# A change to a kernel

A Trainium2 kernel in raw Bass. Each change is traced through the code before it is run; then its result is given, and at the end why.

## The inputs

The reference program's inputs, by name, type and shape:

~~~text
L0_attn_hidden_states: float32 [1, 2048, 512]
L0_attn_q_w: float32 [512, 512]
L0_attn_q_b: float32 [512]
L0_attn_k_w: float32 [512, 512]
L0_attn_k_b: float32 [512]
L0_attn_v_w: float32 [512, 512]
L0_attn_v_b: float32 [512]
L0_attn_o_w: float32 [512, 512]
L0_attn_o_b: float32 [512]
L0_ffn_sw1: float32 [256, 512]
L0_ffn_swg: float32 [256, 512]
L0_ffn_sw2: float32 [512, 256]
L0_ffn_rw1: float32 [16, 256, 128]
L0_ffn_rwg: float32 [16, 256, 128]
L0_ffn_rw2: float32 [16, 128, 256]
L0_ffn_Wg: float32 [16, 512]
L0_ffn_Wdown: float32 [128, 512]
L0_ffn_Wup: float32 [512, 128]
L0_ffn_biases: float32 [16]
L1_attn_w_qkv: float32 [512, 1536]
L1_attn_w_out: float32 [512, 512]
L1_attn_q_gamma: float32 [32]
L1_attn_k_gamma: float32 [32]
L1_ffn_w_router: float32 [512]
L1_ffn_wq: float32 [512, 2048]
L1_ffn_bq: float32 [2048]
L1_ffn_wk: float32 [512, 1024]
L1_ffn_bk: float32 [1024]
L1_ffn_wv: float32 [512, 1024]
L1_ffn_bv: float32 [1024]
L1_ffn_wo: float32 [2048, 512]
L1_ffn_w_gate: float32 [512, 2048]
L1_ffn_w_up: float32 [512, 2048]
L1_ffn_w_down: float32 [2048, 512]
L1_ffn_ln1_w: float32 [512]
L1_ffn_ln2_w: float32 [512]
~~~

## The kernel

This version passes the check below. Parts that the changes do not touch are left out, as marked.

~~~python
# ... lines 1 to 4 stand in the diff
P = 128
F32 = mybir.dt.float32
F32R = mybir.dt.float32r
BF16 = mybir.dt.bfloat16
U32 = mybir.dt.uint32
I32 = mybir.dt.int32
ALU = mybir.AluOpType
ACT = mybir.ActivationFunctionType
AX = mybir.AxisListType.X
T = 2048
D = 512
NT = T // P
NC = D // P
TB = 512
NB = T // TB
BT = TB // P
BANK = 512
# ... lines 22 to 28 left out
SEL = T // 8
NS = SEL // P
NHQ, NHK, HDF = 16, 8, 128
INTER = 2048
# ... lines 33 to 41 left out
def mm3(pe, out, parts, start=True, stop=True, **kw):
    last = None
    for n, ((ah, al), (bh, bl)) in enumerate(parts):
        end = n == len(parts) - 1
        pe.matmul(out, ah, bh, start=start and n == 0, stop=False, **kw)
        pe.matmul(out, ah, bl, start=False, stop=False, **kw)
        last = pe.matmul(out, al, bh, start=False, stop=stop and end, **kw)
    return last
def mm32(pe, out, parts, start=True, stop=True, **kw):
    last = None
    for n, (a, b) in enumerate(parts):
        last = pe.matmul(out, a, b, start=start and n == 0, stop=stop and n == len(parts) - 1, **kw)
    return last
class Memory:
    def __init__(self, nc, stack, tag=""):
        self.nc, self.stack, self.tag = nc, stack, tag
    def sb(self, name, shape, dt=F32):
        return self.stack.enter_context(self.nc.sbuf_tensor(self.tag + name, shape, dt))
    def far(self, name, shape, dt=F32):
# ... lines 61 to 63 left out
def stage_constants(nc, G, first_loads):
    zeroed, made, blocks = G.sem("const_zeroed"), G.sem("const_made"), G.sem("const_blocks")
    with nc.Block() as block:
# ... lines 67 to 70 left out
        def _(pool):
# ... lines 72 to 78 left out
            pool.affine_select(out=G.upper[:, :], in_=G.upper[:, :], compare_op=ALU.is_ge, fill=NEG,
                               base=0, pattern=[[1, P]], channel_multiplier=-1).then_inc(made, 1)
            pool.affine_select(out=G.lower[:, :], in_=G.lower[:, :], compare_op=ALU.is_ge, fill=NEG,
                               base=0, pattern=[[-1, P]], channel_multiplier=1).then_inc(made, 1)
            pool.affine_select(out=G.strict[:, :], in_=G.strict[:, :], compare_op=ALU.is_gt, fill=0.0,
# ... lines 84 to 96 left out
class SplitWeights:
    def __init__(self, G, M, tag, jobs, cols=1024, ring=2, stage=None, first=0, held=0):
# ... lines 99 to 102 left out
        for hi, lo, src in jobs:
            chunks, n = src.shape[1], src.shape[2]
            step = max(1, min(chunks, cols // n))
            for c in range(0, chunks, step):
                part = slice(c * n, (c + step) * n)
                self.pieces.append((hi[:, part], lo[:, part], src[:, c:c + step, :]))
            self.upto.append(len(self.pieces))
        self.stage = stage or M.sb(tag + "stage", [P, ring, max(p[0].shape[1] for p in self.pieces)])
    def at(self, n):
        return self.stage[:, (n + self.first) % self.ring, 0:self.pieces[n][0].shape[1]]
    def load(self, queue, first=0, end=None):
        for n in range(first, len(self.pieces) if end is None else end):
# ... lines 115 to 117 left out
            queue.dma_start(self.at(n).rearrange("p (c n) -> p c n", c=src.shape[1]), src
                            ).then_inc(self.w_in[n % self.ring], 16)
    def high(self, act, first=0, end=None):
        for n in range(first, len(self.pieces) if end is None else end):
# ... lines 122 to 124 left out
            act.activation(hi, self.at(n), ACT.Copy).then_inc(self.w_hi, 1)
    def low(self, dve, first=0, end=None):
        for n in range(first, len(self.pieces) if end is None else end):
            hi, lo = self.pieces[n][:2]
            dve.wait_ge(self.w_hi, n + 1)
            dve.tensor_tensor(lo, self.at(n), raw(hi), ALU.subtract).then_inc(self.w_lo, 1)
# ... lines 131 to 136 left out
def stage_keys(nc, G, I, S, weights):
    x_in = G.x_in
    assert TOKEN_GROUPS[-1][1] == NT
# ... lines 140 to 149 left out
    G.wt_out = G.sem("kv_wtout")
# ... lines 151 to 156 left out
    with ExitStack() as stack:
        M = Memory(nc, stack, "kv_")
# ... lines 159 to 200 left out
        def _(pe):
# ... lines 202 to 209 left out
            def keys(t):
# ... lines 211 to 220 left out
            def values(t):
                if t >= 1:
                    pe.wait_ge(v_ready, t)
                mm3(pe, pss[V], [(x(t, c), w("v", c)) for c in range(NC)]).then_inc(v_mm, 1)
# ... lines 225 to 239 left out
            keys(0)
            transposes(1)
            keys(1)
            weights.ready(pe, 1)
            for t in range(NT):
                if t >= 2:
                    keys(t)
# ... lines 247 to 249 left out
                values(t)
# ... lines 251 to 430 left out
        G.sum_of = sum_of
# ... lines 432 to 439 left out
def stage_experts(nc, G, I, S):
# ... lines 441 to 449 left out
    with ExitStack() as stack:
        M = Memory(nc, stack, "ex_")
        xlh, xll = M.sb("xlh", [P, T], F32R), M.sb("xll", [P, T], F32R)
# ... lines 453 to 457 left out
        wb = M.sb("wb", [P, 2, T])
# ... lines 459 to 462 left out
        G.acc = acc
# ... lines 464 to 624 left out
def stage_attend0(nc, G, I):
    q_mm, e_done, r_done, qp_done, z_mm, zi_done, zs_mm, at_done, link, b_in = (
        G.sem("at_" + n) for n in ("q_mm", "e", "r", "qp", "z_mm", "zi", "zs_mm", "at", "link", "b_in"))
    n_done, nqb_done, sums_made, pair_done, second_done = (G.sem("at_" + n) for n in ("n", "nqb", "sums", "pair", "second"))
    turned, kv_hi, kv_lo, m_mm, m_hi, m_lo = (G.sem("at_" + n) for n in ("turned", "kv_hi", "kv_lo", "m_mm", "m_hi", "m_lo"))
    G.u_mm = G.sem("o0_u_mm")
    acc_hi, acc_lo = G.sem("at_acc_hi"), G.sem("at_acc_lo")
    with ExitStack() as stack:
        M = Memory(nc, stack, "at_")
# ... lines 634 to 849 left out
def stage_output0(nc, G, I, S):
# ... lines 851 to 863 left out
    with ExitStack() as stack:
        M = Memory(nc, stack, "o0_")
# ... lines 866 to 947 left out
        def _(pool):
# ... lines 949 to 964 left out
            for c in range(POOLED):
                part = slice(c * D, (c + 1) * D)
                src = G.stage[:, (PIECES + c) % NC, :]
                pool.wait_ge(k_in[c], 16)
                pool.tensor_copy(G.acch[:, part], src).then_inc(kp_high, 1)
                pool.wait_ge(kp_high, c + 1)
                pool.tensor_tensor(G.accl[:, part], src, raw(G.acch[:, part]), ALU.subtract).then_inc(kp_low, 1)
# ... lines 972 to 1102 left out
        def _(dve):
# ... lines 1104 to 1142 left out
            def key_low(c):
                dve.wait_ge(kh_done, c - POOLED + 1)
                part = slice(c * D, (c + 1) * D)
                dve.tensor_tensor(G.accl[:, part], G.stage[:, (PIECES + c) % NC, :], raw(G.acch[:, part]), ALU.subtract
# ... lines 1147 to 1187 left out
def stage_qkv(nc, G, I, S):
    names = ("q_mm", "k_mm", "v_mm", "sq", "ms", "sd", "rs", "sum", "t2", "y", "yt_mm", "hh", "hl", "v_sb", "link", "ones")
# ... lines 1190 to 1193 left out
    qk_out, v_out = ([G.lasting_sem(f"qkv_{n}{k}") for k in range(2)] for n in ("qk_out", "v_out"))
    G.qk_out, G.v_out = qk_out, v_out
    with ExitStack() as stack:
        M = Memory(nc, stack, "qkv_")
        assert nc.sbuf_base == G.acch_at
# ... lines 1199 to 1201 left out
        assert nc.sbuf_base == G.X_at
# ... lines 1203 to 1209 left out
        scores = G.kvb[0:NT, 0, :]
        vbuf = [vs[:, t % 2, :, :] for t in range(NT - 1)] + [t1[:, :, :].rearrange("p k (h d) -> p (k h) d", d=2 * HD)]
        def last_values(queue):
            queue.dma_start(S.v[:, :, NT - 1, :].rearrange("r p n -> p r n"),
                            vbuf[NT - 1].rearrange("p (r h) n -> p r (h n)", h=2)).then_inc(v_out[(NT - 1) % 2], 16)
        def store_heads(queue, t, k):
            for part, turned in enumerate((yh, yl)):
                queue.dma_start(S.qk[k, part, :, t * P:(t + 1) * P].rearrange("(g p) t -> p g t", p=P),
                                raw(turned[:, t % 2, k, :, :])).then_inc(qk_out[t % 2], 16)
        G.last_heads, G.last_values = store_heads, last_values
# ... lines 1220 to 1222 left out
        def _(sp):
            def first_pair(b):
                for k in range(2):
                    sp.wait_ge(qk_out[k], 64 * (2 * b + 2))
                cols = slice(b * TB, (b + 1) * TB)
                for dst, which in ((G.q0, 0), (G.k0, 1)):
                    for n, part in enumerate((0, which, 1 - which)):
                        sp.dma_start(raw(dst[n * HD:(n + 1) * HD, :, cols]),
                                     S.qk[which, part, 0:2 * HD, cols].rearrange("(h d) t -> d h t", h=2)
                                     ).then_inc(first_in, 16)
            def store_values(t):
                sp.wait_ge(v_sb, t + 1)
                sp.dma_start(S.v[:, :, t, :].rearrange("r p n -> p r n"),
                             vbuf[t].rearrange("p (r h) n -> p r (h n)", h=2)).then_inc(v_out[t % 2], 16)
            for t in range(NT):
# ... lines 1238 to 1243 left out
                if t == BT:
                    sp.wait_ge(score_sb, 1)
                    sp.dma_start(S.score.rearrange("(t p) -> t p", p=P), scores).then_inc(score_out, 16)
# ... lines 1247 to 1255 left out
        def _(pe):
# ... lines 1257 to 1275 left out
            def keys(t):
# ... lines 1277 to 1279 left out
            def values(t):
                wait(pe, v_sb, t - 1)
                if t == 0:
                    for c in range(NC):
                        pe.wait_ge(vwl_done, c + 1)
                        last = mm3(pe, G.ps[4], [(x(0, c), (w["v"][0][:, c * D:(c + 1) * D], w["v"][1][:, c * D:(c + 1) * D]))],
                                   start=c == 0, stop=c == NC - 1)
                    last.then_inc(v_mm, 1)
                else:
                    product(t, "v", 4 + t % 2).then_inc(v_mm, 1)
            pe.transpose(G.ps[7][0:NT, 0:P], G.score[:, :], G.ident[:, :]).then_inc(score_mm, 1)
            keys(0)
            keys(1)
            values(0)
            queries(2)
            keys(2)
            transposes(0)
            values(1)
            transposes(1)
            for t in range(3, NT):
                queries(t)
                keys(t)
                transposes(t - 1)
                if t >= 4:
                    values(t - 2)
            values(NT - 2)
            transposes(NT - 1)
            values(NT - 1)
        @block.scalar
        def _(act):
            def high(t):
                for k in range(2):
                    act.wait_ge(yt_mm, 2 * t + k + 1)
                    if t >= 2:
                        act.wait_ge(qk_out[t % 2], 64 * (t // 2))
                    act.activation(yh[:, t % 2, k, :, :], G.ps[6 + k].rearrange("p (g n) -> p g n", g=NC),
                                   ACT.Copy).then_inc(hh_done, 1)
            def squares(t, k):
                if k == 1:
                    act.wait_ge(k_mm, t + 1)
                elif t >= 2:
# ... lines 1321 to 1328 left out
            def value(t):
# ... lines 1330 to 1332 left out
                elif t >= 2:
                    act.wait_ge(v_out[t % 2], 16 * (t // 2))
# ... lines 1335 to 1337 left out
            act.activation(scores, G.ps[7][0:NT, 0:P], ACT.Copy).then_inc(score_sb, 1)
# ... lines 1339 to 1368 left out
        def _(pool):
            pool.memset(vs[:, :, :, HD:2 * HD], 1.0).then_inc(ones_done, 1)
            for t in range(NT):
# ... lines 1372 to 1378 left out
                if t == NT // 2:
                    pool.wait_ge(y_done, 2 * (t + 1))
                    pool.memset(raw(G.k0[3 * HD:3 * HD + 2, :, :]), 1.0).then_inc(ones_done, 1)
# ... lines 1382 to 1384 left out
        def _(dve):
# ... lines 1386 to 1415 left out
            def value_low(c):
                part = slice(c * D, (c + 1) * D)
                dve.wait_ge(vwh_done, c + 1)
                dve.tensor_tensor(G.wqh[:, part], G.vraw[:, c, :], raw(G.wql[:, part]), ALU.subtract).then_inc(vwl_done, 1)
# ... lines 1420 to 1435 left out
class Plan:
    def __init__(self, b):
        back = WINDOW // P
        q0, q1 = b * BT, (b + 1) * BT
        keys = [(kt, max(q0, kt), min(q1 - 1, kt + back)) for kt in range(max(0, q0 - back), q1)]
        self.keys = sorted(keys, key=lambda k: -(k[2] - k[1]))
        self.maxima = []
        for qt in range(q0, q1):
# ... lines 1444 to 1447 left out
            self.maxima.append((qt, list(zip(cuts, cuts[1:]))))
        self.chunks = 2 * sum(len(c) for _, c in self.maxima)
# ... lines 1450 to 1457 left out
def stage_attend1(nc, G, I, S):
    K3 = 3 * HD
    KM = K3 + 2
    plans = [Plan(b) for b in range(NB)]
    PAIRS = H0 // 2
    keys_before = [sum(len(p.keys) for p in plans[:b]) for b in range(NB)]
    KEYS = sum(len(p.keys) for p in plans)
    chunks_before = [sum(p.chunks for p in plans[:b]) for b in range(NB)]
    CHUNKS = sum(p.chunks for p in plans)
# ... lines 1467 to 1470 left out
    o_out = [G.sem(f"l1_o_out{k}") for k in range(2)]
    den_in, rden, rden_out, z_in, out_o_in, out_o1_in = (
        G.sem("l1_" + n) for n in ("den_in", "rden", "rden_out", "z_in", "out_o_in", "out_o1_in"))
    G.z1_in = G.sem("l1_z1_in")
    den2_in, rden2, rden2_out = (G.sem("l1_" + n) for n in ("den2_in", "rden2", "rden2_out"))
    w_in, w_hi, w_lo, on, ohi = (G.sem("l1_" + n) for n in ("w_in", "w_hi", "w_lo", "on", "ohi"))
    first_in, far_ones = G.sem("l1_first_in"), G.sem("l1_far_ones")
# ... lines 1478 to 1490 stand in the diff
        q, k = [G.q0, M.sb("q", [P, 2, T], F32R)], [G.k0, M.sb("k", [P, 2, T], F32R)]
# ... lines 1492 to 1505 stand in the diff
        G.clear_semaphores()
        block = stack.enter_context(nc.Block())
        def unit(i, u):
            par, b = (u // NB) % 2, u % NB
            pair = i * 2 + u // NB
            return par, b, pair * KEYS + keys_before[b], pair * CHUNKS + chunks_before[b], pair * NB + b
        @block.sync
        def _(sp):
            def load(pair, par, early):
# ... lines 1515 to 1517 left out
                for dst, which, sem in ((q, 0, q_in[par]), (k, 1, k_in[par])):
                    for n, part in enumerate((0, which, 1 - which)):
                        sp.dma_start(raw(dst[par][n * HD:(n + 1) * HD, :, :]),
                                     S.qk[which, part, rows, :].rearrange("(h d) t -> d h t", h=2)).then_inc(sem, 16)
# ... lines 1522 to 1535 left out
            for n in range(2):
                sp.wait_ge(G.qk_out[n], 64 * NT // 2)
                sp.wait_ge(G.v_out[n], 16 * NT // 2)
            load_values(0, 0)
            cols = slice((NB - 1) * TB, T)
            for dst, which in ((q, 0), (k, 1)):
                for n, part in enumerate((0, which, 1 - which)):
                    sp.dma_start(raw(dst[0][n * HD:(n + 1) * HD, :, cols]),
                                 S.qk[which, part, 0:2 * HD, cols].rearrange("(h d) t -> d h t", h=2)
                                 ).then_inc(first_in, 16)
            load(1, 1, True)
            sp.dma_start(sr[:, :], S.score.partition_broadcast(P)).then_inc(sr_in, 16)
            load_routed_qkv(sp, G, I)
            def body(i, first, last):
                for u in range(2 * NB):
# ... lines 1551 to 1555 left out
                    if last and u == NB + 2:
# ... lines 1557 to 1563 left out
                        sp.dma_start(G.out_o1[:, :, :], S.o[:, TB:2 * TB].rearrange("(g p) t -> p g t", p=P)).then_inc(out_o1_in, 16)
# ... lines 1565 to 1585 left out
        assert KEYS % 2 == 0
        def position(u, j):
            return (u // NB) * KEYS + keys_before[u % NB] + j
        def cut(b, j):
            kt, qa, qz = plans[b].keys[j]
            return "diag" if kt == qa else "edge" if kt + plans[b].back == qz else None
        cuts_of = [sum(cut(b, j) is not None for j in range(len(plans[b].keys))) for b in range(NB)]
        def cuts_upto(i, u, j):
            par, b = u // NB, u % NB
            inside = sum(cut(b, n) is not None for n in range(j + 1))
            return (i * 2 + par) * sum(cuts_of) + sum(cuts_of[:b]) + inside
# ... lines 1597 to 1603 stand in the diff
            chunks = [(u, "chunk", h, m, c, k0, k1) for h in range(2)
                      for m, (qt, cuts) in enumerate(plans[u % NB].maxima) for c, (k0, k1) in enumerate(cuts)]
            sequence += chunks[:6] + late + chunks[6:]
            late = [(u, "rows", 0)]
        sequence += late
        SEQ = len(sequence)
        assert SEQ % MB == 0
        chunks_upto = [sum(e[1] == "chunk" for e in sequence[:n + 1]) for n in range(SEQ)]
        rows_upto = [n + 1 - c for n, c in enumerate(chunks_upto)]
        def released(i, n):
            if n < MB:
# ... lines 1615 to 1617 left out
            if sequence[n - MB][1] == "chunk":
                return a_red, i * 2 * CHUNKS + chunks_upto[n - MB]
            return mr_sb, i * 4 * NB + 2 * rows_upto[n - MB]
        work = [0.0]
        for u in range(2 * NB):
            for kt, qa, qz in plans[u % NB].keys:
                work.append(work[-1] + qz - qa + 2)
        def due(i, pos, last):
            def upto(p):
                even = LEAD + round(SEQ * work[p + 1] / work[-1])
                return min(even, 17 + 8 * (p + 1)) if isinstance(i, int) and i == 0 else even
            for n in range(0 if pos < 0 else upto(pos - 2), upto(pos)):
                if n < SEQ:
                    yield i, n
                elif not last:
                    yield i + 1, n - SEQ
        @block.tensor
        def _(pe):
            def maximum(i, n):
                u, kind, h = sequence[n][:3]
                par, b, _, _, no = unit(i, u)
                bank = G.ps[5 + n % MB]
                before = released(i, n)
                if before:
                    wait(pe, *before)
                if kind == "chunk":
                    _, _, _, m, c, k0, k1 = sequence[n]
                    if h == 0 and m == 0 and c == 0:
                        if par == 0 and isinstance(i, int) and i == 0:
                            if b == NB - 1:
                                pe.wait_ge(first_in, 96)
                        elif b == 0:
                            pe.wait_ge(q_in[par], (i + par) * 48)
                            pe.wait_ge(k_in[par], (i + par) * 48)
                    qt = b * BT + m
                    out = bank[:, 0:(k1 - k0) * P]
                    pe.matmul(out, q[par][0:K3, h, qt * P:(qt + 1) * P], k[par][0:K3, h, k0 * P:k1 * P],
                              start=True, stop=True).then_inc(a_mm, 1)
                else:
                    pe.wait_ge(m_done, no + 1)
                    for m in range(BT):
                        last = pe.matmul(bank[0:HD + 2, m * P:(m + 1) * P], mrow[:, m, 0:HD + 2], G.identr[:, :],
                                         start=True, stop=True)
                    last.then_inc(mr_mm, 1)
            def scores(i, u, j):
                par, b, keys, _, no = unit(i, u)
                kt, qa, qz = plans[b].keys[j]
                n = keys + j
                wait(pe, p_done, n - 1)
                if j == 0:
                    pe.wait_ge(mr_sb, 2 * no + 2)
                    if isinstance(i, int) and i == 0 and u == NB:
                        pe.wait_ge(far_ones, 1)
                width = (qz - qa + 1) * P
                slot = step_slot(b, j)
                for h in range(2):
                    bank = G.ps[2 * slot + h]
                    last = pe.matmul(bank[:, 0:width], k[par][0:KM, h, kt * P:(kt + 1) * P],
                                     q[par][0:KM, h, qa * P:(qz + 1) * P], start=True, stop=True)
                last.then_inc(s_mm, 1)
# ... lines 1678 to 1686 left out
            def picks():
                for m in range(NS):
                    for t in range(NT):
                        pe.wait_ge(oh_done, t + 1)
                        last = pe.matmul(G.ps[7][:, 2 * m:2 * m + 2], onehot[:, t, m * P:(m + 1) * P], number[:, t, :],
                                         start=t == 0, stop=t == NT - 1)
                last.then_inc(pick_mm, 1)
            def values(i, u, j):
                par, b, keys, _, no = unit(i, u)
                kt, qa, qz = plans[b].keys[j]
                n = keys + j
                if cut(b, j) is None:
                    pe.wait_ge(p_done, n + 1)
                else:
                    pe.wait_ge(cut_done, cuts_upto(i, u, j))
                if j == 0:
                    wait(pe, o_sb, no)
                    if b == 0:
                        pe.wait_ge(v_in[par], (i + 1) * 16)
# ... lines 1706 to 1712 stand in the diff
                maximum(*at)
            scores(0, 0, 0)
            scores(0, 0, 1)
            def body(i, first, last):
# ... lines 1717 to 1741 stand in the diff
            for n in range(2):
                pool.wait_ge(G.v_out[n], 16 * NT // 2)
                pool.wait_ge(G.qk_out[n], 64 * NT // 2)
            pool.memset(before[:, :], 1.0).then_inc(iota_done, 1)
            pool.iota(numi[:, :], [[1, NT]], base=0, channel_multiplier=0).then_inc(iota_done, 1)
            pool.iota(parti[:, :], [[0, NT]], base=0, channel_multiplier=1).then_inc(iota_done, 1)
            pool.iota(ordi[:, :], [[1, SEL]], base=1, channel_multiplier=0).then_inc(iota_done, 1)
            pool.wait_ge(iota_done, 4)
            pool.affine_select(out=before[:, :], in_=before[:, :], compare_op=ALU.is_gt, fill=0.0, base=0,
                               pattern=[[-1, P]], channel_multiplier=1).then_inc(iota_done, 1)
            def masked(i, u, j):
# ... lines 1753 to 1759 stand in the diff
                pool.affine_select(out=tile, in_=tile, compare_op=ALU.is_ge, fill=0.0, base=0,
                                   pattern=[[0, 2], [sign, P]], channel_multiplier=-sign).then_inc(cut_done, 1)
            pool.wait_ge(iota_done, 5)
            pool.wait_ge(a_red, 2 * MB)
            pool.memset(raw(k[1][K3:KM, :, :]), 1.0).then_inc(far_ones, 1)
            pool.wait_ge(far_ones, 1)
            def body(i, first, last):
                for u in range(2 * NB):
                    for j in range(len(plans[u % NB].keys)):
# ... lines 1769 to 1772 left out
        def _(act):
            for k in range(2):
                G.last_heads(act, NT - 1, k)
            act.wait_ge(kones, 1)
            def exponentials(i, u, j):
                par, b, keys, _, no = unit(i, u)
                kt, qa, qz = plans[b].keys[j]
                n = keys + j
                width = (qz - qa + 1) * P
# ... lines 1782 to 1794 stand in the diff
            def rows(i, n):
                u, kind, h = sequence[n][:3]
                if kind == "rows":
                    par, b, _, _, no = unit(i, u)
                    act.wait_ge(mr_mm, no + 1)
                    for h in range(2):
                        act.activation(q[par][K3:KM, h, b * TB:(b + 1) * TB], G.ps[5 + n % MB][h * HD:h * HD + 2, :],
                                       ACT.Copy).then_inc(mr_sb, 1)
            for at in due(0, -1, False):
                rows(*at)
            def body(i, first, last):
                for u in range(2 * NB):
                    for j in range(0, len(plans[u % NB].keys), 2):
# ... lines 1808 to 1813 left out
                        for at in due(i, position(u, j + 1), last):
                            rows(*at)
# ... lines 1816 to 1829 left out
        def _(dve):
            chain = Chain(dve, link)
            dve.memset(edges[:, P:BANK], 0.0)
            dve.memset(mx[:, :, :, :], NEG)
            dve.tensor_copy(edges[:, BANK:BANK + P], G.lower[:, :])
            dve.tensor_copy(edges[:, 0:P], G.upper[:, :]).then_inc(kones, 1)
            dve.wait_ge(kones, 1)
            def reduce(i, n):
                if sequence[n][1] == "rows":
                    return
                u, _, h, m, c, k0, k1 = sequence[n]
                b, width = u % NB, (k1 - k0) * P
                qt = b * BT + m
                diag, edge = k1 == qt + 1, qt >= plans[b].back and k0 == qt - plans[b].back
                assert not (diag and edge)
                dve.wait_ge(a_mm, i * 2 * CHUNKS + chunks_upto[n])
                if diag or edge:
                    dve.memset(carry[:, n % 4, :], 0.0)
                    masked = edges[:, BANK + P - width:BANK + P] if diag else edges[:, 0:width]
                    dve.tensor_tensor_reduce(cutoff[:, n % 4, 0:width], G.ps[5 + n % MB][:, 0:width], masked, 1.0, NEG,
                                             ALU.add, ALU.max, mx[:, h, m, c:c + 1]).then_inc(a_red, 1)
                else:
                    dve.reduce_max(mx[:, h, m, c:c + 1], G.ps[5 + n % MB][:, 0:width], axis=AX).then_inc(a_red, 1)
                if chunks_upto[n] == (u // NB) * CHUNKS + chunks_before[u % NB] + plans[u % NB].chunks:
                    negate(i, u)
            def negate(i, u):
                par, b, _, chunks, no = unit(i, u)
                pieces = max(len(c) for _, c in plans[b].maxima)
                dve.wait_ge(a_red, chunks + plans[b].chunks)
# ... lines 1859 to 1867 left out
            def segments(t):
                cuts = sorted({*range(0, T + 1, BANK), t * P})
                return list(zip(cuts, cuts[1:]))
            def rank(t, n):
                own, pieces = G.score[:, t:t + 1], segments(t)
                if t == 0 and n == 0:
                    dve.memset(count[:, :, :], 0.0)
                    dve.wait_ge(iota_done, 5)
                    dve.tensor_copy(number[:, :, 0], numi[:, :])
                    dve.tensor_copy(number[:, :, 1], parti[:, :])
                    dve.tensor_copy(onesb[:, :], G.ones[:, :])
                    tokens.done(dve.tensor_copy(order[:, :], ordi[:, :]))
# ... lines 1880 to 1886 stand in the diff
                                                     ALU.is_equal, ALU.mult, accum_out=count[:, t, n:n + 1]))
                if t == NT - 1:
                    tokens.done(dve.reduce_sum(rank_of[:, :], count[:, :, :], axis=AX))
                    dve.tensor_scalar(sel[:, :], rank_of[:, :], float(SEL), None, ALU.is_lt).then_inc(sel_done, 1)
                    dve.wait_ge(sel_done, 1)
            def ranked(position, tiles, first, steps):
                todo = [(t, n) for t in tiles for n in range(len(segments(t)) + 1)]
                upto = lambda p: min(len(todo), max(0, -(-len(todo) * (p - first + 1) // steps)))
                for t, n in todo[upto(position - 1):upto(position)]:
# ... lines 1896 to 1899 left out
            def onehots(tiles):
                for t in tiles:
                    dve.tensor_scalar(onehot[:, t, :], order[:, :], place[:, t:t + 1], None, ALU.is_equal
# ... lines 1903 to 1908 left out
            for at in due(0, -1, False):
                if at[1] == MB:
                    chain.done(dve.tensor_copy(mrow[:, :, :].rearrange("p m n -> p (m n)"), edges[:, P:P + BT * 2 * HD]))
                reduce(*at)
            def body(i, first, last):
                for u in range(2 * NB):
                    for j in range(len(plans[u % NB].keys)):
                        for at in due(i, position(u, j), last) if j % 2 else ():
                            reduce(*at)
                        if first:
                            ranked(position(u, j), range(0, NT // 2), 8, 2 * KEYS - 8)
                        if last:
                            ranked(position(u, j), range(NT // 2, NT), 2, 2 * KEYS - 16)
                        if last and u == 2 * NB - 2 and j % 2 == 0 and j // 2 < NC:
                            c = j // 2
                            part = slice(c * D, (c + 1) * D)
                            dve.wait_ge(w_hi, c // 2 + 1)
                            dve.tensor_tensor(G.out_wl[:, part], wraw[:, c, :], raw(G.out_wh[:, part]), ALU.subtract
# ... lines 1927 to 1944 left out
class Routed:
    ROWS = 4
    def __init__(self, G, M):
# ... lines 1948 to 1951 left out
        self.hT = M.sb("hT", [P, NC, SEL])
# ... lines 1953 to 1990 left out
def stage_output1(nc, G, I, S, R, out):
# ... lines 1992 to 1999 left out
    with ExitStack() as stack:
        M = Memory(nc, stack, "o1_")
        dn = M.sb("dn", [P, H0 * TB // P])
        o_at = nc.sbuf_base
        o = [None, G.out_o1] + [M.sb(f"o{b}", [P, NC, TB]) for b in range(2, NB)]
        z = M.sb("z", [P, 2, NC, TB])
        half = NC * TB * 4
        oh = [G.out_oh] + [nc.alloc_sbuf_tensor_at(f"o1_oh{b}", [P, NC, TB], F32R, offset=G.qw_at + (b % 2) * half)
                           for b in range(1, NB)]
        ol = [G.out_ol, nc.alloc_sbuf_tensor_at("o1_ol1", [P, NC, TB], F32R, offset=G.out_o1_at)]
        ol += [nc.alloc_sbuf_tensor_at(f"o1_ol{b}", [P, NC, TB], F32R, offset=o_at + (b - 2) * half)
# ... lines 2011 to 2014 left out
        def _(sp):
            def values(b):
                cols = slice(b * TB, (b + 1) * TB)
                sp.dma_start(o[b][:, :, :], S.o[:, cols].rearrange("(g p) t -> p g t", p=P)).then_inc(o_in[b - 1], 16)
# ... lines 2019 to 2024 left out
            values(2)
# ... lines 2026 to 2028 left out
            values(3)
# ... lines 2030 to 2051 left out
        def _(act):
# ... lines 2053 to 2058 left out
            for t in range(NT):
# ... lines 2060 to 2062 left out
                elif k == 0:
# ... lines 2064 to 2067 left out
        def _(dve):
# ... lines 2069 to 2079 left out
            for t in range(NT):
# ... lines 2081 to 2086 left out
                elif k == 0:
                    dve.wait_ge(gath, 16 * 4 * NS)
                    R.normalise(dve, chain, R.xs[:, :, :], 0)
                elif k == BT - 1:
# ... lines 2091 to 2121 left out
def stage_routed(nc, G, I, R, out):
# ... lines 2123 to 2125 left out
    names = ("s_mm", "nm", "p", "pn", "pt_mm", "pt", "av_mm", "o", "wo_mm", "x1", "gate")
# ... lines 2127 to 2135 left out
    KU = FK // BANK
    HB = BANK // HDF
    NF = INTER // P
    FB = INTER // BANK
# ... lines 2140 to 2143 left out
    with ExitStack() as stack:
        M = Memory(nc, stack, "ro_")
# ... lines 2146 to 2148 left out
        qT = M.far("qT", [P, NHQ, SEL])
        qT_at = nc.sbuf_top
        assert qT_at == G.qw_at
        M.far("ring1", [P, NC, BANK])
        M.far("ring3", [P, NC, BANK])
        kT = M.far("kT", [P, NHK, SEL])
        kT_at = nc.sbuf_top
        M.far("ring02", [P, 2, NC, BANK])
        assert nc.sbuf_top == G.k0_at
# ... lines 2158 to 2163 left out
        t1, cosT, sinT = M.sb("t1", [P, 3, SEL]), M.sb("cosT", [P, SEL]), M.sb("sinT", [P, SEL])
        pr, pt = M.sb("pr", [P, 3, 3 * P]), M.sb("pt", [P, 2, 3 * P])
# ... lines 2166 to 2168 left out
        at = lambda name, shape, offset, dt=F32R: nc.alloc_sbuf_tensor_at("ro_" + name, shape, dt, offset=offset)
        hTh, hTl = (at(n, [P, NC, SEL], R.bias_at + k * 4 * KB) for k, n in ((1, "hTh"), (2, "hTl")))
        oTh = [at("oTh0", [P, NHQ // 2, SEL], kT_at), at("oTh1", [P, NHQ // 2, SEL], v_at)]
        oTl = at("oTl", [P, NHQ, SEL], qT_at)
        mTh = at("mTh", [P, NF, SEL], qT_at)
        mTl = [at("mTl0", [P, NF // 2, SEL], kT_at), at("mTl1", [P, NF // 2, SEL], v_at)]
        hT2h, hT2l = at("hT2h", [P, NC, SEL], R.bias_at), at("hT2l", [P, NC, SEL], R.hT_at)
        sig, mt = (at(n, [P, 2, BANK], R.bias_at + k * 4 * KB, F32) for k, n in ((1, "sig"), (2, "mt")))
        woA = at("woA", [P, 8, BANK], R.bias_at)
        guA = [at(f"guA{w}", [P, NC, BANK], z_at + w * 8 * KB) for w in range(2)]
        guB = [at("guB0", [P, NC, BANK], G.out_o1_at), at("guB1", [P, NC, BANK], R.rows_at)]
        wo_high = [woA[:, h, :] for h in range(8)] + [guB[h // 4][:, h % 4, :] for h in range(8)]
        wo = [(R.ring32[h // 4][:, h % 4, :], wo_high[h], R.ring[h // 4][:, h % 4, :]) for h in range(NHQ)]
        def value_piece(p):
            u, c = divmod(p, NC)
            cols = slice(u * BANK, (u + 1) * BANK)
# ... lines 2185 to 2188 left out
        def gu_piece(fb, n):
            w, c = divmod(n, NC)
            a = (w * NC + c) * INTER + fb * BANK
            return WA[:, a:a + BANK], (guA, guB)[fb % 2][w][:, c, :], WAr[:, a:a + BANK], R.ln[:, 1, c:c + 1]
        def down_piece(f):
            a = (f % 8) * INTER + (f // 8) * BANK
            low = R.ring[f // 4][:, f % 4, :]
            return R.ring32[f // 4][:, f % 4, :], WAr[:, a:a + BANK], low
# ... lines 2197 to 2199 left out
        def _(sp):
# ... lines 2201 to 2203 left out
            for w, name in ((1, "w_up"), (0, "w_gate")):
# ... lines 2205 to 2208 left out
                part = WA[:, w * NC * INTER:(w + 1) * NC * INTER].rearrange("p (c n) -> p c n", c=NC)
                for fb in range(FB):
                    cols = slice(fb * BANK, (fb + 1) * BANK)
                    sp.dma_start(part[:, :, cols], I[name][:, cols].rearrange("(c p) n -> p c n", p=P)).then_inc(wgu_in[fb], 16)
# ... lines 2213 to 2258 left out
        def _(pe):
            def product(n):
                w, _, h = head(n)
                wait(pe, turn_done, n - 3)
                for c in range(NC):
                    last = pe.matmul(G.ps[n % 4][:, 0:SEL], w[:, c, h * HDF:(h + 1) * HDF], hT[:, c, :], start=c == 0, stop=c == NC - 1)
                last.then_inc(qk_mm, 1)
            def values(n):
                u, m = vunits[n]
                rows = slice(m * P, (m + 1) * P)
                wait(pe, v_done, n - 1)
                if n == 0:
                    pe.wait_ge(hTl_done, NS)
                for c in range(NC):
                    if m == 0:
                        pe.wait_ge(vwl_done, u * NC + c + 1)
                    _, hi, low = value_piece(u * NC + c)
                    last = mm3(pe, G.ps[4 + n % 2], [((hTh[:, c, rows], hTl[:, c, rows]), (hi, low))], start=c == 0, stop=c == NC - 1)
                last.then_inc(v_mm, 1)
# ... lines 2278 to 2283 left out
            for n in range(NH):
                if n == VALUES_AT:
                    for i in range(len(vunits)):
                        values(i)
                product(n)
            def scores(h):
                wait(pe, p_done, NS * (h - 2))
                if h < 2:
                    pe.wait_ge(turn_done, NH)
                    pe.wait_ge(tab_done, 3)
                pe.wait_ge(y_done, NHK + h + 1)
                bank = G.ps[SB[h % 3]]
                for m in range(NS):
                    out = bank[:, m * P:(2 * m + 1) * P]
                    pe.matmul(out, qT[:, h, m * P:(m + 1) * P], kT[:, h * NHK // NHQ, 0:(m + 1) * P],
                              start=m == 0, stop=False, skip_group_check=True)
                    last = pe.matmul(bank[:, 2 * m * P:(2 * m + 1) * P], G.identb[:, :], G.lower[:, :],
                                     start=False, stop=True, skip_group_check=True)
                last.then_inc(s_mm, 1)
# ... lines 2303 to 2308 left out
            def attend(h):
# ... lines 2310 to 2313 left out
                pe.matmul(out[:, 0:2 * P], v[:, 0, cols], pt[:, h % 2, 0:2 * P], start=True, stop=False, skip_group_check=True)
                pe.matmul(out[:, P:2 * P], v[:, 1, cols], pt[:, h % 2, 2 * P:3 * P], start=False, stop=True,
                          skip_group_check=True).then_inc(av_mm, 1)
            pe.wait_ge(v_done, len(vunits))
            scores(0)
            scores(1)
            for h in range(NHQ):
                if h + 2 < NHQ:
                    scores(h + 2)
# ... lines 2323 to 2363 left out
            def down(m, first, end):
                rows = slice(m * P, (m + 1) * P)
                for f in range(first, end):
# ... lines 2367 to 2383 left out
        def _(act):
            act.wait_ge(tab_mm, 1)
            act.activation(cosT[:, :], G.ps[6][:, 0:SEL], ACT.Copy).then_inc(tab_done, 1)
            act.wait_ge(tab_mm, 2)
            for k in range(2):
                act.activation(sinT[k * P // 2:(k + 1) * P // 2, :], G.ps[7][(1 - k) * P // 2:(2 - k) * P // 2, 0:SEL], ACT.Copy
# ... lines 2390 to 2415 left out
            def spread(h):
                act.wait_ge(pt_mm, h + 1)
                wait(act, av_mm, h - 1)
                act.activation(pt[:, h % 2, :], G.ps[2 + h % 2][:, 0:3 * P], ACT.Copy).then_inc(pt_done, 1)
            def output(h):
                act.wait_ge(av_mm, h + 1)
                act.activation(qT[:, h, :], G.ps[4 + h % 2][:, 0:SEL], ACT.Copy).then_inc(o_done, 1)
# ... lines 2423 to 2491 left out
        def _(dve):
            chain = Chain(dve, link)
            def turned(n):
                _, dst, _ = head(n)
                part = G.ps[n % 4][:, 0:SEL]
# ... lines 2497 to 2621 left out
        M = Memory(nc, stack)
# ... lines 2623 to 2647 left out
        G = Globals(nc, stack)
# ... lines 2649 to 2705 left out
            G.out_o1 = Memory(nc, routed).sb("out_o1", [P, NC, TB])
# ... lines 2707 to 2777 left out
~~~

## The check

Each version is built for the chip and then run in the instruction-level simulator with its race detector on. The run must end, and the outputs must be finite and agree with the reference within bounds. A version can fail by a data race, a semaphore race, a deadlock, NaN or inf, wrong values, a read of memory that it has not written, or a refusal by the build. The simulator fills memory that was never written with NaN and refuses most reads of bytes that still belong to an earlier tile.

## Change 1, to the kernel above

~~~diff
--- before.py
+++ after.py
@@ -1,4 +1,5 @@
 from contextlib import ExitStack
+from itertools import accumulate
 import numpy as np
 import concourse.bass as bass
 from concourse import mybir
@@ -1478,13 +1479,15 @@
     nm_done, mh_done, cut_done = G.sem("l1_nm"), G.sem("l1_mh"), G.sem("l1_cut")
     sr_in, iota_done, se_link, sel_done, pos_mm, oh_done, pick_mm = (G.sem("se_" + n) for n in (
         "sr_in", "iota", "link", "sel", "pos_mm", "oh", "pick_mm"))
-    PR = 4
+    PR, NEAR = 6, 4
     LEAD = 37
-    PLACES, PICKS = 0, 8
+    BATCHES = [[4], [2, 2, 4], [2, 2, 2, 2, 4], [2, 2, 2, 2, 4]]
+    PLACES = 0
     MB = 3
     with ExitStack() as stack:
         M = Memory(nc, stack, "l1_")
         edges, cutoff, carry = M.sb("edges", [P, BANK + P]), G.stage, M.sb("carry", [P, 4, 1])
+        far = M.sb("far", [P, PR - NEAR, 2, TB])
         mx, nm = M.sb("mx", [P, 2, BT, 3]), M.sb("nm", [P, 2, BT])
         mrow = M.sb("mrow", [P, BT, 2 * HD], F32R)
         M.sb("aligned", [P, 4])
@@ -1492,14 +1495,14 @@
         v0_at = nc.sbuf_base
         v = [M.sb(f"v{par}", [P, NT, 2, 2 * HD]) for par in range(2)]
         wraw = nc.alloc_sbuf_tensor_at("l1_wraw", [P, NC, D], F32, offset=v0_at)
-        pt = nc.alloc_sbuf_tensor_at("l1_pt", [P, PR, 2, TB], F32, offset=G.qw_at)
+        pt = nc.alloc_sbuf_tensor_at("l1_pt", [P, NEAR, 2, TB], F32, offset=G.qw_at)
         ob = M.sb("ob", [P, 2, TB])
         dn, dn2 = M.sb("dn", [P, 2 * H0 * TB // P]), M.sb("dn2", [P, H0 * TB // P])
-        sr, junk, same = G.out_o1[:, :, :].rearrange("p g n -> p (g n)"), M.sb("junk", [P, 2, T], BF16), M.sb("same", [P, 2, P])
+        sr, junk, same = G.out_o1[:, :, :].rearrange("p g n -> p (g n)"), M.sb("junk", [P, 2, BANK], BF16), M.sb("same", [P, 2, P])
         count, rank_of, sel = M.sb("count", [P, NT, 6]), M.sb("rank", [P, NT]), M.sb("sel", [P, NT], BF16)
         place, numi, ordi = M.sb("place", [P, NT]), M.sb("numi", [P, NT], I32), M.sb("ordi", [P, SEL], I32)
         order, before = M.sb("order", [P, SEL]), M.sb("before", [P, P])
-        onehot, number = junk[:, :, :].rearrange("p a (b n) -> p (a b) n", n=SEL), M.sb("number", [P, NT, 2], BF16)
+        onehot, number = nc.alloc_sbuf_tensor_at("l1_onehot", [P, NT, SEL], BF16, offset=v0_at), M.sb("number", [P, NT, 2], BF16)
         onesb, parti = M.sb("onesb", [P, P], BF16), M.sb("parti", [P, NT], I32)
         picked = M.sb("picked", [P, NS, 2])
         turn = M.sb("turn", [P, 2])
@@ -1597,7 +1600,8 @@
         def step_slot(b, j):
             return (keys_before[b] + j) % 2
         def step_part(b, j):
-            return (keys_before[b] + j) % PR
+            n = (keys_before[b] + j) % PR
+            return pt[:, n, :, :] if n < NEAR else far[:, n - NEAR, :, :]
         assert all(len(p.keys) % 2 == 0 for p in plans) and KEYS % PR == 0
         sequence, late = [], []
         for u in range(2 * NB):
@@ -1706,7 +1710,7 @@
                 bank = G.ps[4]
                 for h in range(2):
                     last = pe.matmul(bank[h * 2 * HD:(h + 1) * 2 * HD, (qa - b * BT) * P:(qz + 1 - b * BT) * P],
-                                     v[par][:, kt, h, :], pt[:, step_part(b, j), h, 0:(qz - qa + 1) * P],
+                                     v[par][:, kt, h, :], step_part(b, j)[:, h, 0:(qz - qa + 1) * P],
                                      start=j == 0, stop=j == len(plans[b].keys) - 1)
                 last.then_inc(av_mm, 1)
             for at in due(0, -1, False):
@@ -1717,25 +1721,32 @@
                 for u in range(2 * NB):
                     b = u % NB
                     end = last and u == 2 * NB - 1
-                    steps = len(plans[b].keys)
-                    for j in range(0, steps, 2):
-                        events = list(due(i, position(u, j + 1), last))
-                        ahead = min(MB, len(events)) if j + 2 < steps else len(events)
-                        for at in events[:ahead]:
-                            maximum(*at)
+                    assert sum(BATCHES[b]) == len(plans[b].keys)
+                    for j, size in zip(accumulate([0] + BATCHES[b][:-1]), BATCHES[b]):
+                        events = [at for n in range(1, size, 2) for at in due(i, position(u, j + n), last)]
                         if end and j == PLACES:
                             places()
-                        if end and j == PICKS:
-                            picks()
-                        for n in range(2):
-                            if j + 2 < steps:
-                                scores(i, u, j + 2 + n)
-                            elif not end:
-                                scores(i, u + 1, n)
-                        for at in events[ahead:]:
-                            maximum(*at)
-                        values(i, u, j)
-                        values(i, u, j + 1)
+                        if size == 2:
+                            for at in events[:MB]:
+                                maximum(*at)
+                            scores(i, u, j + 2)
+                            scores(i, u, j + 3)
+                            for at in events[MB:]:
+                                maximum(*at)
+                        else:
+                            for n, part in ((2, events[:2]), (3, events[2:MB])):
+                                for at in part:
+                                    maximum(*at)
+                                scores(i, u, j + n)
+                            for at in events[MB:]:
+                                maximum(*at)
+                            if end:
+                                picks()
+                            else:
+                                scores(i, u + 1, 0)
+                                scores(i, u + 1, 1)
+                        for n in range(size):
+                            values(i, u, j + n)
             looped(pe, PAIRS // 2, body)
         @block.gpsimd
         def _(pool):
@@ -1753,7 +1764,7 @@
                 par, b, keys, _, no = unit(i, u)
                 kt, qa, qz = plans[b].keys[j]
                 at, sign = (0, 1) if cut(b, j) == "diag" else ((qz - qa) * P, -1)
-                tile = pt[:, step_part(b, j), :, at:at + P]
+                tile = step_part(b, j)[:, :, at:at + P]
                 pool.wait_ge(p_done, keys + j + 1)
                 wait(pool, cut_done, cuts_upto(i, u, j) - 1)
                 pool.tensor_tensor(turn[:, :], before[:, 0:2], before[:, 0:2], ALU.mult)
@@ -1782,13 +1793,17 @@
                 slot = step_slot(b, j)
                 act.wait_ge(s_mm, n + 1)
                 wait(act, av_mm, n - PR + 1)
-                act.activation(pt[:, step_part(b, j), :, 0:width],
+                act.activation(step_part(b, j)[:, :, 0:width],
                                G.banks[:, 2 * slot:2 * slot + 2, 0:width], ACT.Exp, scale=scale).then_inc(p_done, 1)
             def output(i, u):
                 par, b, keys, _, no = unit(i, u)
                 act.wait_ge(av_mm, keys + len(plans[b].keys))
                 if i_at_least(i, u, 2):
                     act.wait_ge(o_out[b % 2], (i * 4 + (u // 2)) * 64)
+                if not i_at_least(i, u, 1):
+                    for n in range(2):
+                        act.wait_ge(G.v_out[n], 16 * NT // 2)
+                        act.wait_ge(G.qk_out[n], 64 * NT // 2)
                 act.activation(ob[:, b % 2, :], G.ps[4], ACT.Copy).then_inc(o_sb, 1)
             def i_at_least(i, u, n):
                 return not isinstance(i, int) or i * 2 * NB + u >= n
@@ -1880,7 +1895,7 @@
                     dve.wait_ge(sr_in, 16)
                 if n < len(pieces):
                     k0, k1 = pieces[n]
-                    dve.tensor_scalar(junk[:, t % 2, k0:k1], sr[:, k0:k1], own, 0.0, ALU.is_ge if k1 <= t * P else ALU.is_gt,
+                    dve.tensor_scalar(junk[:, t % 2, 0:k1 - k0], sr[:, k0:k1], own, 0.0, ALU.is_ge if k1 <= t * P else ALU.is_gt,
                                       ALU.add, accum_out=count[:, t, n:n + 1])
                     return
                 tokens.done(dve.scalar_tensor_tensor(same[:, t % 2, :], sr[:, t * P:(t + 1) * P], own, before[:, :],
~~~

### Trace

**Step 1. The hunks, in order.**
- Import: `accumulate`.
- Constants: `PR` goes from 4 to 6 with `NEAR = 4`. `BATCHES` replaces the step of two; `PICKS` goes.
- Buffers: new `far` [P, 2, 2, 512] fp32, 8 KiB per partition, before `mx`. `pt` keeps 4 parts. `junk` shrinks from 8 KiB to 2 KiB. `onehot` leaves `junk` for `v0_at`.
- `step_part` returns a view of `pt` or `far`; `values`, `masked` and `exponentials` use it.
- PE body: batches of 2 or 4, with new places for `places()`, `picks()` and next-block scores.
- ACT `output`: waits on `v_out` and `qk_out` at the first block.
- DVE `rank`: each segment writes `junk[:, t % 2, 0:k1 - k0]`.

**Step 2. Batch arithmetic.** The `BATCHES` sums are 4, 8, 12, 12, which the new assertion ties to `len(plans[b].keys)`. A window of 8 tiles gives exactly those counts, so KEYS = 36 and 36 % 6 == 0 satisfies `KEYS % PR == 0`. `accumulate([0] + BATCHES[b][:-1])` gives starts [0], [0,2,4] and [0,2,4,6,8]. In block 1, trip j=0 issues scores 2,3 then values 0,1; j=2 issues scores 4,5 then values 2,3; j=4 (size 4) issues scores 6,7, next 0,1, then values 4 to 7. Each key is scored once and consumed once. Initial `scores(0, 0, 0)` and `scores(0, 0, 1)` supply the first two.

**Step 3. Can the six parts be overwritten early?** Key n uses part n % 6, and each pair starts at a multiple of 36, so the numbering stays aligned. ACT does `wait(act, av_mm, n - PR + 1)`: for n = 6 it needs 1, so value 0 has completed. For n = 40 it needs 35, so value 34 is done. For parts with a cut, Pool waits `p_done` and PE waits `cut_done` before reading, so `av_mm` also covers Pool's write. Parts 4 and 5 are `far[:, 0]` and `far[:, 1]`, first written by exp 4 and exp 5. Reuse is ordered by `av_mm`.

**Step 4. Does delaying values by four keys deadlock?** At a size-4 batch starting at global key n, values through n-1 are issued. Its furthest score is n+5, which waits for exp n+3; that exp needs value n-3 only. Exp n+5 needs value n-1. Neither needs a value issued later. With the old four parts exp n+5 would have needed n+1, so PR = 6 is what lets it run before the batch's values. Score slots alternate, and `wait(pe, p_done, n - 1)` frees key n-2's banks.

**Step 5. Do the `maximum` events lock with the scores?** ACT's printed order takes `due` rows at each odd position. Take the first batch: `due(0, -1)` gives events 0 to 16, position 1 gives 17 to 32, and position 3 the next dozen or so. PE issues two events, score 2, one event, score 3, then the rest. Score 3 waits for exp 1, which ACT performs before the rows of position 1. A later event needing `mr_sb` from a row in position 1 finds ACT past exp 1. One needing a row of position 3 finds exps 2 and 3 fed already, because scores 2 and 3 precede `events[MB:]`. The first three events depend only on events of earlier batches. DVE waits `a_mm` in the same event order. Lines 1808 to 1813, with the place of `output`, are left out. All events of the final steps preceded their values before too, and a call taken after the previous block's values has no reverse dependence.

**Step 6. `places` and `picks` in the last block.** `places()` now precedes the events at u = 7. Are any left? `work` adds width + 1 per key: 144 per pair, 288 in all, 240 before u = 7. `upto` is then 37 + 240/288 of SEQ. That exceeds SEQ for any SEQ under about 222; `mx` has three pieces per tile, so SEQ is at most 4·16·3 + 8 = 200. Later events are suppressed by `last`, so the list is empty. `picks()` waits `oh_done` for 16 tiles before values 8 to 11. The onehots follow selection and placement, neither of which reads those values in printed lines; the exact onehot calls are left out.

**Step 7. `onehot` over `wraw` and `v[0]`.** `onehot` is 16·256·2 = 8 KiB at `v0_at`, exactly the `wraw` range and half of `v[0]`. PE's last use of `v[0]` is in pair parity 0, before `wraw` is loaded. DVE's last `wraw` read is u = 6, j = 6, position 54, after `w_hi` reached 2, so both ACT reads have ended. Ranking runs over steps 2 to about 57, and place comes from `places()` in u = 7. The onehot writes therefore follow all those readers. `picks` still waits `oh_done`, so no read precedes its writer.

**Step 8. `junk` at shared bytes.** Segment widths are at most 512, so each fits `BANK`. Consecutive segments of one t now overwrite `junk[:, t % 2, 0:...]` with no printed wait between an odd position's call and the following even one. Is that a data race? Nobody reads `junk`; each result goes to its own `count[:, t, n]`. The Trainium skill's page on PSUM says VectorE's queue is strict FIFO, and its VectorE page says the next op starts after the pipe empties but that this does not make a same-engine read-after-write safe. Here there is only a write after a write, of dead data. Whether the detector objects to that pair is not settled by a printed line; it remains a residual risk.

**Step 9. Moved addresses and the new ACT waits.** Everything from `mx` to `junk` moves up 8 KiB, later buffers 2 KiB. Could `ob` now fall on bytes that the previous stage's DMAs still read? At i = 0, u = 0 `output` waits 128 on each `v_out` and 512 on each `qk_out`, the totals SP and Pool already use, so ob is ordered. `count` is written from position 8 on, after reductions whose PE work follows `values` waiting on `o_sb`. q, k and v loads follow SP's waits. Early `mx`, `mrow` and `far` writes sit below `q[1]`; what earlier occupied those bytes is left out. Net growth is 2 KiB and the total cannot be formed.

**Step 10. Operand legality.** `far` is fp32 SBUF like `pt`; PE reads the same column shape, ACT writes [P, 2, width], Pool touches SBUF only. The onehot remains bf16 on 128 partitions.

**Step 11. Weighing.** No certain fault emerges. The riskiest new access is exp writing `far`, closed by `wait(act, av_mm, n - PR + 1)`. Remaining doubts are the back-to-back `junk` writes and the unseen owners of shifted bytes, both data-race doubts. The forecast is a pass.

Verdict before the run: it passes the check (chance of passing: 75 in 100).

### Result

The version failed with a data race.

~~~text
RaceCondition: Single-core race (core 0)
WRITE(l1_junk) without proper synchronization with prior op WRITE(l1_junk) which is DVE instruction #1061, but this WRITE is only synchronized with DVE instructions through #1054.
Prior Instruction I-12816 : DVE TensorScalarPtr out=[dt.bfloat16@l1_junk_set:[[1024, 128], [1, 512]], dt.float32@l1_count_set+1:[[96, 128], [1, 1]]] in=[dt.float32@out_o1_set+512:[[2048, 128], [1, 512]], dt.float32@score_set:[[16, 128], [1, 1]], 0] op0=AluOpType.is_gt reverse0=False op1=AluOpType.add reverse1=False apply_transpose=False is_tensor_scalar_addr=False is_scalar_tensor_tensor=False is_tensor_tensor_scan=False negate_second_output=False 
Current Instruction I-12817 : DVE TensorScalarPtr out=[dt.bfloat16@l1_junk_set:[[1024, 128], [1, 512]], dt.float32@l1_count_set+2:[[96, 128], [1, 1]]] in=[dt.float32@out_o1_set+1024:[[2048, 128], [1, 512]], dt.float32@score_set:[[16, 128], [1, 1]], 0] op0=AluOpType.is_gt reverse0=False op1=AluOpType.add reverse1=False apply_transpose=False is_tensor_scalar_addr=False is_scalar_tensor_tensor=False is_tensor_tensor_scan=False negate_second_output=False 
~~~

## Trying a fix

Step 8 already named this pair. Both outputs are `l1_junk_set` with 512 columns at offset 0, the prior write being segment 1 (`count`+1, `out_o1`+512) and the current one segment 2 (`count`+2, `out_o1`+1024) of t = 0. DVE is synchronized only through #1054, not #1061, so each segment's write must complete before the next.

~~~diff
--- before.py
+++ after.py
@@ -1896,6 +1896,7 @@
                 if n < len(pieces):
                     k0, k1 = pieces[n]
-                    dve.tensor_scalar(junk[:, t % 2, 0:k1 - k0], sr[:, k0:k1], own, 0.0, ALU.is_ge if k1 <= t * P else ALU.is_gt,
-                                      ALU.add, accum_out=count[:, t, n:n + 1])
+                    tokens.done(dve.tensor_scalar(junk[:, t % 2, 0:k1 - k0], sr[:, k0:k1], own, 0.0,
+                                                  ALU.is_ge if k1 <= t * P else ALU.is_gt,
+                                                  ALU.add, accum_out=count[:, t, n:n + 1]))
                     return
                 tokens.done(dve.scalar_tensor_tensor(same[:, t % 2, :], sr[:, t * P:(t + 1) * P], own, before[:, :],
~~~

`tokens.done` evidently orders the next DVE instruction, since `sel` reads `rank_of` right after one. Wrapping each segment therefore orders every reuse of `junk` and keeps the buffer at 2 KiB. It adds 76 increments to that chain, 4 for each of four tiles and 5 for each of twelve; its waits need only earlier DVE work, so no new cycle arises. The shifted buffers, `far` and `onehot` could still hide a second race. Chance of passing: 77 in 100.

The patched version passed the check.

The patched version passed, which confirms that a wait after every segment orders the reuse of `junk` and that no other fault stops this check. It was not run on a chip. The definition of `tokens.done` is not printed; that it makes the next VectorE instruction wait is inferred from its uses, and the pass agrees with it. The patch orders the overwrite and keeps the 2 KiB buffer, `far` and the batches. It gives up letting neighbouring segments run without a wait. The wait after a tile's last segment is more than `junk` needs, because `same` is another buffer.

## Why change 1 failed

The deciding rule comes from the message: two VectorE writes of the same bytes need a wait or an explicit drain between them, and order in the engine's queue does not count as either for this check.

In the passing kernel `junk[:, t % 2, k0:k1]` gave each segment of a tile its own columns. The same columns came back only two tiles later, with the `tokens.done` of each tile in between.

On a chip no harm is expected (not run): the Trainium skill's page on PSUM calls VectorE's queue strict FIFO, and no printed line reads `junk`.

The trace in hindsight. Step 8 reached the right place and left it open. It saw the pair with "no printed wait between an odd position's call and the following even one". It then set strict FIFO order and dead data against that, and left the detector's view as a residual risk.

The neighbouring code pointed to the answer: `dve.wait_ge(sel_done, 1)` follows a VectorE instruction that had incremented `sel_done` itself, so program order on that engine was not relied on there. Working out `upto` would have made the pair concrete. Tiles 0 to 7 hold 46 entries in `todo`; with first 8 and 64 steps, `upto` is 2 at position 9 and 3 at position 10. Position 10 is j = 6 of its block, where `if j % 2 else ()` gives no `reduce`, so n = 1 and n = 2 stand next to each other.

Step 11 then weighed this as a mere doubt beside the shifted addresses. Its "No certain fault emerges" was false, and the riskiest new access was the reuse of `junk`, not the exp that writes `far`. A slip that had no part in the failure is in step 7, which calls the 8 KiB of `onehot` "half of `v[0]`". `v[0]` holds 16 · 2 · 2 · HD fp32 values per partition, which is 256 · HD bytes. The output rows `h * 2 * HD:(h + 1) * 2 * HD` for two heads must fit 128 partitions, so HD is at most 32 and `v[0]` at most 8 KiB. `onehot` therefore covers all of `v[0]`, as `wraw` does.

To carry over. When a change lets several VectorE instructions write the same bytes, as a shrunken scratch output does, look for a wait or an explicit drain before each later write that covers the earlier one, directly or through another engine. This checker reports the unordered overwrite even if nobody reads the scratch.
